# Rebalancing the gate and hidden staging buffers (SG, H) of the feed-forward stage across ScalarE, VectorE and GpSimd

A Trainium2 kernel in raw Bass, reviewed for correctness before it was run.

## The reference

~~~python
import numpy as np
import jax
import jax.numpy as jnp
def _softmax(x, axis=-1):
    return jax.nn.softmax(x, axis=axis)
def _gelu(x):
    return jax.nn.gelu(x, approximate=True)
def _silu(x):
    return jax.nn.silu(x)
def _sigmoid(x):
    return jax.nn.sigmoid(x)
def _layernorm(x, axis=-1, eps=1e-05):
    m = jnp.mean(x, axis=axis, keepdims=True)
    v = jnp.var(x, axis=axis, keepdims=True)
    return (x - m) / jnp.sqrt(v + eps)
def _scatter_add(tgt, idx, src, axis=0):
    return tgt.at[idx].add(src)
def _segment_sum(src, seg, n):
    return jax.ops.segment_sum(src, seg, n)
kernel_name = 'mk_macaron_d1_jaxref_r4_b8b996'
def setup_inputs(seed: int=0):
    np.random.seed(seed)
    _w = jnp.asarray
    def _L0_attn_setup():
        import jax, jax.numpy as jnp
        import numpy as np
        D_MODEL = 256
        D_STATE = 128
        D_CONV = 4
        EXPAND = 2
        DT_RANK = max(16, D_MODEL // 16)
        D_INNER = EXPAND * D_MODEL
        BATCH = 4
        SEQ = 1024
        key = jax.random.key(seed)
        ks = jax.random.split(key, 11)
        s = 0.02
        return {'x': jax.random.normal(ks[0], (BATCH, SEQ, D_MODEL), jnp.float32), 'in_proj_w': jax.random.normal(ks[1], (2 * D_INNER, D_MODEL), jnp.float32) * s, 'conv_w': jax.random.normal(ks[2], (D_INNER, 1, D_CONV), jnp.float32) * 0.2, 'conv_b': jax.random.normal(ks[3], (D_INNER,), jnp.float32) * 0.02, 'x_proj_w': jax.random.normal(ks[4], (DT_RANK + 2 * D_STATE, D_INNER), jnp.float32) * s, 'dt_proj_w': jax.random.normal(ks[5], (D_STATE, DT_RANK), jnp.float32), 'dt_proj_b': jax.random.uniform(ks[6], (D_STATE,), jnp.float32, -1.0, 1.0), 'A_log': -jnp.exp(jax.random.normal(ks[7], (D_STATE,), jnp.float32)) - 1.0, 'D': jax.random.normal(ks[8], (D_INNER,), jnp.float32) * 0.02, 'C_proj_w': jax.random.normal(ks[9], (D_INNER, D_STATE), jnp.float32) * s, 'out_proj_w': jax.random.normal(ks[10], (D_MODEL, D_INNER), jnp.float32) * s}
    _L0_attn_in = _L0_attn_setup()
    def _L0_ffn_setup():
        import jax, jax.numpy as jnp
        import numpy as np
        DIM = 256
        HIDDEN = 768
        SCALE = 1.0 / 127.0
        def _dequant(w_int, dtype):
            return w_int.astype(dtype) * jnp.asarray(SCALE, dtype)
        key = jax.random.key(seed)
        k_x, k_g, k_u, k_d = jax.random.split(key, 4)
        x = jax.random.normal(k_x, (4, 512, DIM), dtype=jnp.float32)
        w_gate = jax.random.randint(k_g, (HIDDEN, DIM), -127, 128, dtype=jnp.int32)
        w_up = jax.random.randint(k_u, (HIDDEN, DIM), -127, 128, dtype=jnp.int32)
        w_down = jax.random.randint(k_d, (DIM, HIDDEN), -127, 128, dtype=jnp.int32)
        return {'x': x, 'w_gate': w_gate, 'w_up': w_up, 'w_down': w_down}
    _L0_ffn_in = _L0_ffn_setup()
    _d = {'L0_attn_x': _L0_attn_in['x'], 'L0_attn_in_proj_w': _L0_attn_in['in_proj_w'], 'L0_attn_conv_w': _L0_attn_in['conv_w'], 'L0_attn_conv_b': _L0_attn_in['conv_b'], 'L0_attn_x_proj_w': _L0_attn_in['x_proj_w'], 'L0_attn_dt_proj_w': _L0_attn_in['dt_proj_w'], 'L0_attn_dt_proj_b': _L0_attn_in['dt_proj_b'], 'L0_attn_A_log': _L0_attn_in['A_log'], 'L0_attn_D': _L0_attn_in['D'], 'L0_attn_C_proj_w': _L0_attn_in['C_proj_w'], 'L0_attn_out_proj_w': _L0_attn_in['out_proj_w'], 'L0_ffn_w_gate': _L0_ffn_in['w_gate'], 'L0_ffn_w_up': _L0_ffn_in['w_up'], 'L0_ffn_w_down': _L0_ffn_in['w_down']}
    _x0 = _d['L0_attn_x']
    _d['L0_attn_x'] = jax.random.normal(jax.random.fold_in(jax.random.key(seed), 1), (2, 2048, 256), dtype=_x0.dtype)
    del _x0
    return _d
def reference(L0_attn_x, L0_attn_in_proj_w, L0_attn_conv_w, L0_attn_conv_b, L0_attn_x_proj_w, L0_attn_dt_proj_w, L0_attn_dt_proj_b, L0_attn_A_log, L0_attn_D, L0_attn_C_proj_w, L0_attn_out_proj_w, L0_ffn_w_gate, L0_ffn_w_up, L0_ffn_w_down):
    def _L0_attn_ref(x, in_proj_w, conv_w, conv_b, x_proj_w, dt_proj_w, dt_proj_b, A_log, D, C_proj_w, out_proj_w):
        import jax, jax.numpy as jnp
        import numpy as np
        D_MODEL = 256
        D_STATE = 128
        D_CONV = 4
        EXPAND = 2
        DT_RANK = max(16, D_MODEL // 16)
        D_INNER = EXPAND * D_MODEL
        BATCH = 4
        SEQ = 1024
        B, L, _ = x.shape
        xz = x @ in_proj_w.T
        x_in, z = jnp.split(xz, 2, axis=-1)
        xc = jnp.transpose(x_in, (0, 2, 1))
        xc = jax.lax.conv_general_dilated(xc, conv_w, window_strides=(1,), padding=[(D_CONV - 1, 0)], dimension_numbers=('NCH', 'OIH', 'NCH'), feature_group_count=D_INNER)
        xc = xc + conv_b[None, :, None]
        xc = jnp.transpose(xc, (0, 2, 1))
        ssm = xc @ x_proj_w.T
        dt_r, Bm, _Cm = jnp.split(ssm, [DT_RANK, DT_RANK + D_STATE], axis=-1)
        delta = jax.nn.softplus(dt_r @ dt_proj_w.T + dt_proj_b)
        delta = jnp.clip(delta, 0.001, 0.1)
        A = -jnp.exp(A_log)
        A_bar = jnp.exp(delta * A)
        A_safe = jnp.where(jnp.abs(A) > 1e-08, A, jnp.ones_like(A))
        B_bar = (A_bar - 1.0) / A_safe * Bm
        def step(h, ab_bb):
            ab, bb = ab_bb
            h = ab * h + bb
            return (h, h)
        a_t = jnp.transpose(A_bar, (1, 0, 2))
        b_t = jnp.transpose(B_bar, (1, 0, 2))
        h0 = jnp.zeros((B, D_STATE), x.dtype)
        _, hs = jax.lax.scan(step, h0, (a_t, b_t))
        y = jnp.einsum('lbn,dn->bld', hs, C_proj_w)
        y = y + xc * D
        out = y * jax.nn.silu(z) @ out_proj_w.T
        return out
    def _L0_ffn_ref(x, w_gate, w_up, w_down):
        import jax, jax.numpy as jnp
        import numpy as np
        DIM = 256
        HIDDEN = 768
        SCALE = 1.0 / 127.0
        def _dequant(w_int, dtype):
            return w_int.astype(dtype) * jnp.asarray(SCALE, dtype)
        wg = _dequant(w_gate, x.dtype)
        wu = _dequant(w_up, x.dtype)
        wd = _dequant(w_down, x.dtype)
        gate = jnp.einsum('bsd,hd->bsh', x, wg)
        up = jnp.einsum('bsd,hd->bsh', x, wu)
        h = jax.nn.silu(gate) * up
        return jnp.einsum('bsh,dh->bsd', h, wd)
    x = L0_attn_x
    x = x + 0.5 * _L0_ffn_ref(_layernorm(x, axis=-1), L0_ffn_w_gate, L0_ffn_w_up, L0_ffn_w_down)
    x = x + _L0_attn_ref(_layernorm(x, axis=-1), L0_attn_in_proj_w, L0_attn_conv_w, L0_attn_conv_b, L0_attn_x_proj_w, L0_attn_dt_proj_w, L0_attn_dt_proj_b, L0_attn_A_log, L0_attn_D, L0_attn_C_proj_w, L0_attn_out_proj_w)
    x = x + 0.5 * _L0_ffn_ref(_layernorm(x, axis=-1), L0_ffn_w_gate, L0_ffn_w_up, L0_ffn_w_down)
    return x
_drawn_inputs = setup_inputs
def setup_inputs(seed=0):
    import zlib
    import numpy as np
    out = dict(_drawn_inputs(seed))
    spreads = {}
    factors = {'L0_attn_in_proj_w': 8.0,
     'L0_attn_conv_w': 8.0,
     'L0_attn_conv_b': 8.0,
     'L0_attn_x_proj_w': 8.0,
     'L0_attn_dt_proj_w': 8.0,
     'L0_attn_dt_proj_b': 21.794,
     'L0_attn_A_log': 8.0,
     'L0_attn_D': 64.0,
     'L0_attn_C_proj_w': 8.0,
     'L0_attn_out_proj_w': 8.0}
    for name, (base, spread) in spreads.items():
        noise = np.random.default_rng([zlib.crc32(name.encode()), seed]).standard_normal(out[name].shape)
        drawn = base * np.exp(spread * noise) if base else spread * noise
        out[name] = jnp.asarray(drawn.astype(out[name].dtype))
    for name, factor in factors.items():
        out[name] = (out[name] * factor).astype(out[name].dtype)
    return out
~~~

## The kernel before

This version passed the check below.

Parts that the change does not touch are left out, as marked.

~~~python
from contextlib import ExitStack
import concourse.bass as bass
from concourse import mybir
P = 128
B, L, D = 2, 2048, 256
TILE = 512
NB = TILE // P
STEPS = L // TILE
KD = D // P
HID = 768
HC = HID // P
INNER = 512
IC = INNER // P
N = 128
RANK = 16
TAPS = 4
EPS = 1e-5
QUANT = 1.0 / 127.0
XS = 256.0
SMALL = 0.0625
F32, F16, BF16, I32 = mybir.dt.float32, mybir.dt.float16, mybir.dt.bfloat16, mybir.dt.int32
U32 = mybir.dt.uint32
ALU = mybir.AluOpType
ACT = mybir.ActivationFunctionType
AX = mybir.AxisListType
RING = 4
SSM_STEPS = 8
LAST = 2 * STEPS
def has(part, h):
    return {"A": -1 <= h <= LAST - 2, "B": 0 <= h <= LAST - 1, "C": 1 <= h <= LAST}[part]
ORDER = (("iz0", "B"), ("ix0", "B"), ("ix1", "B"), ("ix2", "B"), ("turn0", "C"), ("iz1", "B"), ("turn1", "C"),
# ... lines 32 to 39 left out
FIRST = (("fill", "g0", -1), ("fill", "u0", -1), ("fill", "g1", -1), ("fill", "u1", -1), ("count0", "", -1),
# ... lines 41 to 57 left out
FINAL = (("iz0", "B", 7), ("ix0", "B", 7), ("ix1", "B", 7), ("ix2", "B", 7), ("turn0", "C", 7),
# ... lines 59 to 70 left out
PARTS = [(w, j) for w in "gud" for j in range(HC // 2)]
FILLS = [part for what, part, h in FIRST if what == "fill"]
def plan():
    number, reader, count = {}, {}, dict.fromkeys(("norm", "turn", "split", "ffn", "token", "ring", "w_dve", "w_act"), 0)
    def take(family, part, h, n=1):
        number[family, part, h] = count[family]
# ... lines 77 to 79 left out
    for what, part, h in (*FIRST, *middle, *FINAL):
# ... lines 81 to 89 left out
        elif what[:-1] in ("gate", "up"):
            if what == "gate0":
                take("ffn", part, h)
                if part == "A" and h > 0:
                    take("norm", part, h)
                    take("split", part, h)
            reader[take("ring", what + part, h)] = ("h" if what[0] == "u" else "sg",
                                                    HC * number["ffn", part, h] + int(what[-1]) + 1)
        elif what[:-1] == "xp":
            reader[take("ring", what + part, h)] = ("pc", h + 1) if what == "xp0" else ("bm", h + 1)
# ... lines 100 to 102 left out
NUMBER, READER = plan()
class Half:
    def __init__(self, h):
        self.h = h
        self.b, self.f = h % 2, 1 - h % 2
    def has(self, part):
        return has(part, self.h)
    def number(self, family, part, more=0, back=0):
        return NUMBER[family, part, self.h - back] + more
    def index(self, more=0):
        return self.h + more
    def tile(self, part):
        return (self.h + 1) // 2 - (part == "C")
    def bank(self, what, part="B"):
        at = NUMBER["ring", what + part, self.h]
        return at % RING, at // RING + 1
    def before(self, what, part="B"):
        at = NUMBER["ring", what + part, self.h] - RING
        return READER[at] if at >= 0 else (None, 0)
def wait(eng, sem, value):
    if not isinstance(value, int) or value > 0:
        eng.wait_ge(sem, value)
def macaron(nc, x, in_w, conv_w, conv_b, xp_w, dt_w, dt_b, a_log, d_skip, c_w, out_w, wg, wu, wd, out):
    with ExitStack() as ctx:
        def sb(name, shape, dt=F32):
            return ctx.enter_context(nc.sbuf_tensor(name, shape, dt))
        def psum(name):
            return ctx.enter_context(nc.psum_tensor(name, [P, 512], F32))
        def sem(name):
            return ctx.enter_context(nc.semaphore(name))
        S2 = range(B)
        X = [sb(f"x{s}", [P, NB, D]) for s in S2]
        XPRE = [sb(f"xpre{s}", [P, NB, D]) for s in S2]
        XH = [sb(f"xh{s}", [P, KD, TILE], F16) for s in S2]
        XL = [sb(f"xl{s}", [P, KD, TILE], F16) for s in S2]
        HH = [sb(f"hh{s}", [P, HC, TILE], F16) for s in S2]
        HL = [sb(f"hl{s}", [P, HC, TILE], F16) for s in S2]
        XI = [sb(f"xi{s}", [P, IC, TILE + 4]) for s in S2]
        XC = [sb(f"xc{s}", [P, IC, TILE]) for s in S2]
        SZ = [sb(f"sz{s}", [P, IC, TILE]) for s in S2]
        YU = [sb(f"yu{s}", [P, IC, TILE]) for s in S2]
        HS = [sb(f"hs{s}", [P, TILE]) for s in S2]
        CARRY = sb("carry", [P, B])
        XN = sb("xn", [P, NB, D])
        XS16 = sb("xs16", [P, 2, NB, D], F16)
        XT = sb("xt", [P, 2, NB, KD, P], F16)
        XCH = sb("xch", [P, IC, TILE], F16)
        XCL = sb("xcl", [P, IC, TILE], F16)
        SG = sb("sg", [P, 2, TILE])
        H = sb("h", [P, 3, TILE])
        SP = sb("sp", [P, TILE])
        DL = sb("dl", [P, TILE])
        DA = sb("da", [P, TILE])
        EX = sb("ex", [P, TILE])
        BM = sb("bm", [P, TILE])
        SER = sb("ser", [P, TILE])
        AB = SP
        BB = sb("bb", [P, TILE])
        ST, MV, MN, VO, VI, VE, RS = ({k: sb(f"{name}_{k}", [P, NB, *w]) for k in ("A", "Bnext", "C")}
                                      for name, w in (("st", [6]), ("mv", [3]), ("mn", []), ("vo", []),
                                                      ("vi", []), ("ve", []), ("rs", [])))
        NEGH = sb("negh", [P, NB])
        IDN = sb("idn", [P, P])
        WG2, WG3, WU2, WU3 = (sb(n, [P, KD, HID], BF16) for n in ("wg2", "wg3", "wu2", "wu3"))
        WD2, WD3 = (sb(n, [P, HC, D], BF16) for n in ("wd2", "wd3"))
        WG = sb("wg", [P, KD, HID], BF16)
        WU = sb("wu", [P, KD, HID], BF16)
        WD = sb("wd", [P, HC, D], BF16)
        WIH = sb("wih", [P, KD, 2 * INNER], F16)
        WIL = sb("wil", [P, KD, 2 * INNER], F16)
        WXH = [sb(f"wxh{n}", [P, IC, N], F16) for n in range(2)]
        WXL = [sb(f"wxl{n}", [P, IC, N], F16) for n in range(2)]
        WC = sb("wc", [P, INNER])
        WO = sb("wo", [P, IC, D])
        CW = sb("cw", [P, IC, TAPS])
        CB = sb("cb", [P, IC])
        DS = sb("ds", [P, IC])
        DTB = sb("dtb", [P, 1])
        AL = sb("al", [P, 1])
        A = sb("a", [P, 1])
        NM = sb("nm", [P, 1], I32)
        IA = sb("ia", [P, 1])
        ONE = sb("one", [P, 1])
        SPARE = sb("spare", [1, 5])
        NSM = sb("nsm", [P, 1])
        NA = sb("na", [P, 1])
        WMX = sb("wmx", [P, 2 * HC + KD])
        GUD = slice(0, 2 * HC), slice(2 * HC, 2 * HC + KD)
        OVER = sb("over", [P, 2 * HC + KD])
        FLAG = sb("flag", [1, 2], I32)
        ER = sb("er", [P, 1])
        EK = sb("ek", [P, 1])
        EY = sb("ey", [P, 1])
        E2 = sb("e2", [P, 1], I32)
        HSC = sb("hsc", [P, HC])
        HSM = sb("hsm", [P, HC])
        HSI = sb("hsi", [P, HC])
        RMX = sb("rmx", [P, 2 * IC])
        RSC = sb("rsc", [P, 2 * IC])
        RIV = sb("riv", [P, 2 * IC])
        RW3 = sb("rw3", [P, IC])
        XSC = sb("xsc", [P, 1])
        CBA = sb("cba", [P, IC])
        XCB = sb("xcb", [P, IC])
        XM = sb("xm", [P, 1])
        XMB = BB[:, 0:P]
        XRM = sb("xrm", [P, 2])
        XRS = sb("xrs", [P, 2])
        XRI = sb("xri", [P, 2])
        DTN = sb("dtn", [P, RANK])
        XPD = DL[0:RANK, :]
        DTT = DA[0:RANK, 0:N]
        NGI = HH[0][:, :, :].bitcast(I32).rearrange("p c (u f) -> p (c u) f", f=D)
        NUI = HL[0][:, :, :].bitcast(I32).rearrange("p c (u f) -> p (c u) f", f=D)
        NDI = HH[1][:, :, :].bitcast(I32).rearrange("p c t -> p (c t)").rearrange("p (a h) -> p a h", h=HID)
        NG = SZ[0][:, 0:3, :].rearrange("p c (u f) -> p (c u) f", f=D)
        NU = SZ[1][:, 0:3, :].rearrange("p c (u f) -> p (c u) f", f=D)
        ND = YU[0][:, 0:3, :].rearrange("p c t -> p (c t)").rearrange("p (a h) -> p a h", h=HID)
        NI = XC[0][:, :, :].rearrange("p c (u f) -> p (c u) f", f=D)
        NIS = XC[1][:, :, :].rearrange("p c (u f) -> p (c u) f", f=D)
        NX = YU[1][:, 0, :]
        NXS = YU[0][:, 3, :]
        NTS = SZ[0][:, 3, :]
        NC = YU[1][:, 1, :].rearrange("p (m n) -> p m n", n=N)
        NO = YU[1][:, 2:4, :]
# ... lines 228 to 259 left out
        d_full = [sem(f"d_full{j}") for j in range(2)]
        sg_ready, h_ready, hh_ready, hl_ready = sem("sg_ready"), sem("h_ready"), sem("hh_ready"), sem("hl_ready")
        xi_ready, xi_free, conv_step = sem("xi_ready"), sem("xi_free"), sem("conv_step")
        xc_begun = sem("xc_begun")
# ... lines 264 to 268 left out
        def xrows(s, t):
            return x[s, bass.ds(t * TILE, TILE), :].rearrange("(b p) d -> p b d", p=P)
        def orows(s, t):
            return out[s, bass.ds(t * TILE, TILE), :].rearrange("(b p) d -> p b d", p=P)
        block = ctx.enter_context(nc.Block())
        @block.sync
        def _(sp):
# ... lines 276 to 282 left out
            sp.dma_start(NX, xp_w[RANK:RANK + N, :]).then_inc(ld["x"], 16)
            sp.dma_start(XPD, xp_w[0:RANK, :]).then_inc(ld["dt"], 16)
            sp.dma_start(DTN[:, :], dt_w).then_inc(ld["dt"], 16)
            sp.dma_start(CW[:, :, :], conv_w.rearrange("(m p) o k -> p m (o k)", p=P)).then_inc(ld["small"], 16)
            sp.dma_start(CB[:, :], conv_b.rearrange("(m p) -> p m", p=P), allow_slow_non_contiguous=True).then_inc(ld["small"], 16)
            sp.dma_start(DS[:, :], d_skip.rearrange("(m p) -> p m", p=P), allow_slow_non_contiguous=True).then_inc(ld["small"], 16)
            sp.dma_start(DTB[:, :], dt_b.rearrange("(p o) -> p o", o=1)).then_inc(ld["small"], 16)
            sp.dma_start(AL[:, :], a_log.rearrange("(p o) -> p o", o=1)).then_inc(ld["small"], 16)
            sp.dma_start(NC, c_w.rearrange("(m p) n -> p m n", p=P)).then_inc(ld["c"], 16)
            sp.dma_start(NO, out_w.rearrange("(a p) i -> p a i", p=P)).then_inc(ld["o"], 16)
            def half(g):
                if g.has("A") and g.h > 0:
                    sp.wait_ge(res_done, 2 * g.number("token", "A", back=2) + 2)
                    sp.dma_start(XPRE[g.f][:, :, :], xrows(g.f, g.tile("A"))).then_inc(ld_x[g.f], 16)
                if g.has("A") and g.h > 0:
                    if g.h > 1:
                        sp.wait_ge(h_ready, HC * g.number("ffn", "A", back=1) + HC)
                    for n, split in enumerate((s_hi, s_lo)):
                        sp.wait_ge(split, 2 * g.number("split", "A") + 2)
                        sp.dma_start_transpose(XT[:, n, :, :, :].rearrange("p b k t -> p (b k) t"),
                                               XS16[:, n, :, :].rearrange("p b d -> p (b d)")).then_inc(turned[n], 16)
                if g.has("C"):
                    for j in range(2):
                        blocks = slice(2 * j, 2 * j + 2)
                        sp.wait_ge(res_done, 2 * g.number("token", "C") + j + 1)
                        sp.dma_start(orows(g.f, g.tile("C"))[:, blocks, :], X[g.f][:, blocks, :])\
                            .then_inc(st_y[g.f], 16)
            for h in range(1, LAST + 1):
                half(Half(h))
            for s in S2:
                sp.wait_ge(st_y[s], 32 * STEPS)
        @block.gpsimd
        def _(pool):
            pool.memset(IDN[:, :], 0.0).then_inc(idn_zero, 1)
            pool.wait_ge(idn_zero, 1)
            pool.affine_select(out=IDN[:, :], in_=IDN[:, :], compare_op=ALU.not_equal, fill=1.0, base=0,
                               pattern=[[-1, P]], channel_multiplier=1).then_inc(idn_ready, 1)
            pool.memset(NEGH[:, :], -0.5).then_inc(negh_ready, 1)
            def root(g, k):
                pool.wait_ge(ln_step, 4 * g.number("norm", k) + 4)
                pool.tensor_tensor(RS[k][:, :], VE[k][:, :], NEGH[:, 0:NB], ALU.pow).then_inc(rs_ready, 1)
            def cast_down():
                pool.wait_ge(ld["d"], 16)
                pool.tensor_copy(ND, NDI).then_inc(cast_d, 1)
            def hidden_low(g, k, chunks=range(HC)):
                for c in chunks:
                    pool.wait_ge(hh_ready, HC * g.number("ffn", k) + c + 1)
                    j = (HC * NUMBER["ffn", k, g.h] + c) % 3
                    pool.tensor_tensor(HL[g.f][:, c, :], H[:, j, :], HH[g.f][:, c, :], ALU.subtract)\
                        .then_inc(hl_ready, 1)
            def conv_low(g, chunks):
                for m in chunks:
                    pool.wait_ge(xch_ready, IC * g.index() + m + 1)
                    pool.tensor_tensor(XCL[:, m, :], XC[g.b][:, m, :], XCH[:, m, :], ALU.subtract)\
                        .then_inc(xcl_ready, 1)
            def gate_y(g, chunks):
                for m in chunks:
                    pool.wait_ge(sz_ready, IC * g.index() + m + 1)
                    pool.wait_ge(yu_half, IC * g.index() + m + 1)
                    pool.tensor_tensor(YU[g.b][:, m, :], YU[g.b][:, m, :], SZ[g.b][:, m, :], ALU.mult)\
                        .then_inc(yu_ready, 1)
            def half(g):
                B, C, A = g.has("B"), g.has("C"), g.has("A")
                ahead, prior = Half(g.h + 1), Half(g.h - 1)
                if C:
                    root(g, "C")
                if A and g.h > 0:
                    root(g, "A")
                if B:
                    conv_low(g, (0,))
                if C:
                    hidden_low(g, "C", (0,))
                if B:
                    conv_low(g, (1,))
                if C:
                    hidden_low(g, "C", (1, 2))
                if B:
                    conv_low(g, (2, 3))
                if C:
                    hidden_low(g, "C", (3, 4, 5))
                if A:
                    hidden_low(g, "A", (0, 1, 2, 3, 4, 5))
                if B:
                    gate_y(g, (0, 1, 2, 3))
                if A:
                    root(g, "Bnext")
            before, start, late, last = Half(-1), Half(0), Half(LAST - 1), Half(LAST)
            pool.wait_ge(negh_ready, 1)
            root(before, "A")
            root(start, "A")
            hidden_low(before, "A", (0,))
            cast_down()
            hidden_low(before, "A", (1, 2, 3, 4, 5))
            root(before, "Bnext")
            conv_low(start, (0, 1, 2, 3))
# ... lines 378 to 393 left out
        def _(act):
# ... lines 395 to 401 left out
            def cast(w, j):
                nat, ints, load, done = (NG, NGI, ld_g, cast_g) if w == "g" else (NU, NUI, ld_u, cast_u)
                act.wait_ge(load[j], 16)
                act.activation(nat[:, 2 * j:2 * j + 2, :], ints[:, 2 * j:2 * j + 2, :], ACT.Copy).then_inc(done, 1)
            def filled(what):
                at = NUMBER["ring", what, -1]
                act.wait_ge(q_full[at % RING], at // RING + 1)
                return q[at % RING]
            def fill(what):
                w, j = what[0], int(what[1])
                bank = filled(what)
                pair = bank[:, :].rearrange("p (k h) -> p k h", k=2)
                if w in "gu":
                    act.activation((WG if w == "g" else WU)[:, :, 2 * P * j:2 * P * (j + 1)], pair, ACT.Copy)\
                        .then_inc(w_act, 1)
                elif w == "d":
                    act.wait_ge(const_ready, 1)
                    act.activation(WD[:, 2 * j, :], bank[:, 0:D], ACT.Copy, scale=HSI[:, 2 * j:2 * j + 1])
                    act.activation(WD[:, 2 * j + 1, :], bank[:, D:2 * D], ACT.Copy,
                                   scale=HSI[:, 2 * j + 1:2 * j + 2]).then_inc(w_act, 1)
                elif w == "i":
                    act.activation(WIH[:, j // 2, 512 * (j % 2):512 * (j % 2 + 1)], bank[:, :], ACT.Copy)\
                        .then_inc(w_hi, 1)
                elif w in "xt":
                    act.activation(WXH[int(w == "t")][:, :, :].rearrange("p k n -> p (k n)"), bank[:, :], ACT.Copy)\
                        .then_inc(w_hi, 1)
                elif w == "c":
                    act.activation(WC[:, :], bank[:, :], ACT.Copy).then_inc(w_act, 1)
                else:
                    act.activation(WO[:, 2 * j:2 * j + 2, :], pair, ACT.Copy).then_inc(w_act, 1)
            def copy_rank():
                act.wait_ge(dt_turned, 1)
                act.activation(DTT, tp[0][0:RANK, 0:N], ACT.Copy).then_inc(dtt_ready, 1)
            def scale_x(n):
                act.wait_ge(xrow_ready, n + 1)
                if n == 0:
                    act.activation(NXS, NX, ACT.Copy, scale=XRS[:, 0:1]).then_inc(x_scaled, 1)
                else:
                    act.activation(NTS, filled("dt0")[:, :], ACT.Copy, scale=XRS[:, 1:2]).then_inc(w_act, 1)
            def scale_row(c):
                act.wait_ge(rows_ready, 1)
                act.activation(NIS[:, c, :], NI[:, c, :], ACT.Copy, scale=RSC[:, c:c + 1]).then_inc(in_scaled, 1)
            def norm_hi(g, k, halves=range(KD)):
                for kc in halves:
                    act.wait_ge(t_full[kc], g.number("turn", k) + 1)
                    act.activation(XH[g.f][:, kc, :], tp[kc][:, :], ACT.Copy, scale=XS).then_inc(t_hi[kc], 1)
            def split_hi(g, halves):
                for j in halves:
                    act.wait_ge(xn_ready, 2 * g.number("norm", "A") + j + 1)
                    if j == 0:
                        wait(act, turned[0], 16 * g.number("split", "A"))
                    act.activation(XS16[:, 0, 2 * j:2 * j + 2, :], XN[:, 2 * j:2 * j + 2, :], ACT.Copy, scale=XS)\
                        .then_inc(s_hi, 1)
            def gate(g, k, chunks):
                first = HC * NUMBER["ffn", k, g.h]
                for c in chunks:
                    bank, uses = g.bank(f"gate{c}", k)
                    act.wait_ge(q_full[bank], uses)
                    wait(act, h_ready, HC * g.number("ffn", k) + c - 1)
                    act.activation(SG[:, (first + c) % 2, :], q[bank][:, :], ACT.Silu, scale=QUANT / XS)\
                        .then_inc(sg_ready, 1)
            def hidden_high(g, k, chunks):
                first = HC * NUMBER["ffn", k, g.h]
                for c in chunks:
                    act.wait_ge(h_ready, HC * g.number("ffn", k) + c + 1)
                    act.activation(HH[g.f][:, c, :], H[:, (first + c) % 3, :], ACT.Copy).then_inc(hh_ready, 1)
            def conv_begin(g, chunks):
                if g.h == 0:
                    act.wait_ge(const_ready, 2)
                wait(act, yu_half, IC * g.index(-1))
                for m in chunks:
                    bank, uses = g.bank(f"ix{m}")
                    act.wait_ge(q_full[bank], uses)
                    act.activation(XC[g.b][:, m, :], q[bank][:, :], ACT.Identity, bias=CB[:, m:m + 1],
                                   scale=RW3[:, m:m + 1]).then_inc(xc_begun, 1)
            def conv_in(g, chunks):
                wait(act, xi_free, g.index(-1))
                for m in chunks:
                    bank, uses = g.bank(f"ix{m}")
                    act.wait_ge(q_full[bank], uses)
                    act.activation(XI[g.b][:, m, TAPS - 1:TAPS - 1 + TILE], q[bank][:, :], ACT.Copy,
                                   scale=RIV[:, m:m + 1]).then_inc(xi_ready, 1)
            def conv_high(g, chunks):
                for m in chunks:
                    act.wait_ge(conv_step, (TAPS - 1) * (IC * g.index() + m + 1))
                    act.activation(XCH[:, m, :], XC[g.b][:, m, :], ACT.Copy).then_inc(xch_ready, 1)
            def silu_z(g, chunks):
                wait(act, yu_ready, IC * g.index(-1))
                for m in chunks:
                    bank, uses = g.bank(f"iz{m}")
                    act.wait_ge(q_full[bank], uses)
                    act.activation(SZ[g.b][:, m, :], q[bank][:, :], ACT.Silu,
                                   scale=RIV[:, IC + m:IC + m + 1]).then_inc(sz_ready, 1)
            def softplus_exp(g):
                if g.h == 0:
                    act.wait_ge(unscale_ready, 1)
                act.wait_ge(pc_ready, g.index(1))
                act.activation(SP[:, :], SP[:, :], ACT.Exp, scale=XRI[:, 1:2]).then_inc(ep_ready, 1)
            def softplus_log(g):
                act.wait_ge(ep_ready, g.index(1))
                act.activation(SP[:, :], SP[:, :], ACT.Ln, bias=ONE[:, 0:1]).then_inc(sp_ready, 1)
            def decay_relu(g):
                if g.h == 0:
                    act.wait_ge(const_ready, 3)
                act.wait_ge(ssm_step, SSM_STEPS * g.index() + 1)
                act.activation(EX[:, :], DL[:, :], ACT.Relu, bias=NSM[:, 0:1], scale=NA[:, 0:1])\
                    .then_inc(ex_ready, 1)
            def decay_exp(g):
                act.wait_ge(ex_ready, 2 * g.index() + 1)
                act.activation(EX[:, :], EX[:, :], ACT.Exp, scale=-1.0).then_inc(ex_ready, 1)
            def input_in(g):
                bank, uses = g.bank("xp1")
                act.wait_ge(q_full[bank], uses)
                act.activation(BM[:, :], q[bank][:, :], ACT.Copy, scale=IA[:, 0:1]).then_inc(bm_ready, 1)
            def half(g):
                B, C, A = g.has("B"), g.has("C"), g.has("A")
# ... lines 518 to 716 left out
        def _(dve):
# ... lines 718 to 720 left out
            def stats(g, k, blocks):
                if k == "A":
                    dve.wait_ge(ld_x[g.f], 16 * g.tile("A") + 16)
# ... lines 724 to 734 left out
                dve.tensor_tensor(MV[k][:, :, 0], ST[k][:, :, 1], ST[k][:, :, 4], ALU.add)
                dve.tensor_tensor(MV[k][:, :, 1], ST[k][:, :, 1], ST[k][:, :, 4], ALU.subtract)
                dve.tensor_tensor(MV[k][:, :, 2], ST[k][:, :, 2], ST[k][:, :, 5], ALU.add).then_inc(ln_step, 1)
                dve.wait_ge(ln_step, at + 2)
                dve.tensor_scalar(MN[k][:, :], MV[k][:, :, 0], 0.5, None, ALU.mult)
                dve.scalar_tensor_tensor(out=VO[k][:, :], in0=MV[k][:, :, 1], scalar=0.25, in1=MV[k][:, :, 1],
                                         op0=ALU.mult, op1=ALU.mult)
                dve.tensor_scalar(VI[k][:, :], MV[k][:, :, 2], 1.0 / D, EPS, ALU.mult, ALU.add)\
                    .then_inc(ln_step, 1)
                dve.wait_ge(ln_step, at + 3)
                dve.tensor_tensor(VE[k][:, :], VO[k][:, :], VI[k][:, :], ALU.add).then_inc(ln_step, 1)
            def normalize(g, k, blocks=range(NB)):
                src = XPRE[g.f] if k == "A" else X[g.f]
                if blocks[0] == 0:
                    if k == "A" and g.h > 0:
                        dve.wait_ge(t_full[KD - 1], g.number("turn", "C", 1))
                    else:
                        wait(dve, t_full[KD - 1], g.number("turn", k))
                    if k == "Bnext" and g.h > 0:
                        dve.wait_ge(s_hi, 2 * g.number("split", "A", 1))
                    dve.wait_ge(rs_ready, g.number("norm", k, 1))
                for b in blocks:
                    ins = dve.tensor_scalar(XN[:, b, :], src[:, b, :], MN[k][:, b:b + 1],
                                            RS[k][:, b:b + 1], ALU.subtract, ALU.mult)
                    if b % 2:
                        ins.then_inc(xn_ready, 1)
            def norm_lo(g, k, halves=range(KD)):
                for kc in halves:
                    dve.wait_ge(t_hi[kc], g.number("turn", k, 1))
                    dve.scalar_tensor_tensor(out=XL[g.f][:, kc, :], in0=tp[kc][:, :], scalar=XS,
                                             in1=XH[g.f][:, kc, :], op0=ALU.mult, op1=ALU.subtract)\
                        .then_inc(t_lo[kc], 1)
            def split_lo(g, halves):
                for j in halves:
                    dve.wait_ge(s_hi, 2 * g.number("split", "A") + j + 1)
                    if j == 0:
                        wait(dve, turned[1], 16 * g.number("split", "A"))
                    dve.scalar_tensor_tensor(out=XS16[:, 1, 2 * j:2 * j + 2, :], in0=XN[:, 2 * j:2 * j + 2, :],
                                             scalar=XS, in1=XS16[:, 0, 2 * j:2 * j + 2, :],
                                             op0=ALU.mult, op1=ALU.subtract).then_inc(s_lo, 1)
            def hidden(g, k, chunks):
                for c in chunks:
                    n = HC * g.number("ffn", k) + c
                    first = HC * NUMBER["ffn", k, g.h] + c
                    bank, uses = g.bank(f"up{c}", k)
                    dve.wait_ge(q_full[bank], uses)
                    dve.wait_ge(sg_ready, n + 1)
                    wait(dve, hl_ready, n - 2)
                    dve.scalar_tensor_tensor(out=H[:, first % 3, :], in0=SG[:, first % 2, :],
                                             scalar=HSM[:, c:c + 1], in1=q[bank][:, :],
                                             op0=ALU.mult, op1=ALU.mult).then_inc(h_ready, 1)
            def residual(g, k, j):
                s = g.b if k == "B" else g.f
                if k == "A":
                    wait(dve, st_y[s], 32 * g.tile("A"))
                dve.wait_ge(d_full[j], g.number("token", k, 1))
                src = XPRE[s] if k == "A" else X[s]
                dve.scalar_tensor_tensor(
                    out=X[s][:, 2 * j:2 * j + 2, :], in0=dp[j][:, :].rearrange("p (b d) -> p b d", d=D),
                    scalar=1.0 if k == "B" else 0.5 * QUANT, in1=src[:, 2 * j:2 * j + 2, :],
                    op0=ALU.mult, op1=ALU.add).then_inc(res_done, 1)
            def conv(g, m, taps):
                s = g.b
                for k in taps:
                    if k == TAPS - 2:
                        dve.wait_ge(xc_begun, IC * g.index() + m + 1)
                        dve.wait_ge(xi_ready, IC * g.index() + m + 1)
                    else:
                        dve.wait_ge(conv_step, (TAPS - 1) * (IC * g.index() + m) + TAPS - 2 - k)
                    dve.scalar_tensor_tensor(out=XC[s][:, m, :], in0=XI[s][:, m, k:k + TILE],
                                             scalar=CW[:, m, k:k + 1], in1=XC[s][:, m, :],
                                             op0=ALU.mult, op1=ALU.add).then_inc(conv_step, 1)
            def halo(g):
                s = g.b
                dve.wait_ge(conv_step, (TAPS - 1) * IC * g.index(1))
                dve.tensor_copy(XI[s][:, :, 0:TAPS - 1], XI[s][:, :, TILE:TILE + TAPS - 1]).then_inc(xi_free, 1)
            def delta_in(g):
                bank, uses = g.bank("xp0")
                dve.wait_ge(q_full[bank], uses)
                dve.tensor_scalar(SP[:, :], q[bank][:, :], DTB[:, 0:1], 0.0, ALU.add, ALU.min)\
                    .then_inc(pc_ready, 1)
            def delta(g):
                dve.wait_ge(sp_ready, g.index(1))
                dve.tensor_scalar(DL[:, :], SP[:, :], 0.001, 0.1, ALU.max, ALU.min).then_inc(ssm_step, 1)
                dve.wait_ge(ssm_step, SSM_STEPS * g.index() + 1)
                dve.tensor_scalar(DA[:, :], DL[:, :], A[:, 0:1], -SMALL, ALU.mult, ALU.max).then_inc(ssm_step, 1)
            def series(g, terms):
                at = SSM_STEPS * g.index()
                for n in terms:
                    dve.wait_ge(ssm_step, at + 2 + n)
                    if n < 3:
                        dve.scalar_tensor_tensor(out=SER[:, :], in0=(SER if n else DA)[:, :], scalar=(4.0, 12.0, 24.0)[n],
                                                 in1=DA[:, :], op0=ALU.add, op1=ALU.mult).then_inc(ssm_step, 1)
                    else:
                        dve.tensor_scalar(SER[:, :], SER[:, :], 1.0 / 24.0, 1.0, ALU.mult, ALU.add)\
                            .then_inc(ssm_step, 1)
# ... lines 831 to 840 left out
            def scan(g):
                s = g.b
                dve.wait_ge(ssm_step, SSM_STEPS * g.index(1))
                wait(dve, carried, g.index())
                dve.tensor_tensor_scan(HS[s][:, :], AB[:, :], BB[:, :], CARRY[:, s:s + 1],
                                       ALU.mult, ALU.add).then_inc(hs_ready, 1)
            def carry(g):
                s = g.b
                dve.wait_ge(hs_ready, g.index(1))
                dve.tensor_copy(CARRY[:, s:s + 1], HS[s][:, TILE - 1:TILE]).then_inc(carried, 1)
            def skip_y(g, chunks):
                for m in chunks:
# ... lines 853 to 932 left out
            def in_proj_low(n):
                j = (0, 2, 1, 3)[n]
                at = NUMBER["ring", f"i{j}", -1]
                cols = slice(512 * (j % 2), 512 * (j % 2 + 1))
                dve.wait_ge(w_hi, n + 1)
                dve.tensor_tensor(WIL[:, j // 2, cols], q[at % RING][:, :], WIH[:, j // 2, cols], ALU.subtract)\
                    .then_inc(w_dve, 1)
            def x_proj_low(n):
                at = NUMBER["ring", ("x0", "t0")[n], -1]
                dve.wait_ge(w_hi, IC + n + 1)
                high, low = (w[n][:, :, :].rearrange("p k n -> p (k n)") for w in (WXH, WXL))
# ... lines 944 to 966 left out
            def x_proj_scale(n):
# ... lines 968 to 970 left out
                else:
                    at = NUMBER["ring", "dt0", -1]
                    dve.wait_ge(q_full[at % RING], at // RING + 1)
                    rows = q[at % RING][:, :]
# ... lines 975 to 1016 left out
            def half(g):
                B, C, A = g.has("B"), g.has("C"), g.has("A")
# ... lines 1019 to 1250 left out
        def _(pe):
            pe.wait_ge(idn_ready, 1)
            def turn(dst, src, ident=None):
                return pe.transpose(dst, src, IDN[:, :] if ident is None else ident)
            readers = {"sg": sg_ready, "h": h_ready, "bm": bm_ready, "pc": pc_ready, "ix": xi_ready,
                       "iz": sz_ready, "cp": yu_half, "w_act": w_act, "w_dve": w_dve}
            def turn_weights(bank, w, j):
# ... lines 1258 to 1269 left out
            def fill(what):
# ... lines 1271 to 1274 left out
                pe.wait_ge(*loaded[w])
                at = NUMBER["ring", what, -1]
                if at >= RING:
                    who, count = READER[at - RING]
# ... lines 1279 to 1310 left out
            def turn_norm(g, k, part):
                if part == 0:
                    for kc in range(KD):
                        wait(pe, t_lo[kc], g.number("turn", k))
                pe.wait_ge(xn_ready, 2 * g.number("norm", k) + part + 1)
                for b in (2 * part, 2 * part + 1):
# ... lines 1317 to 1367 left out
            def onto_tokens(g, k, j, terms, more=(), blocks=(0, 1), waits={}):
                if blocks[0] == 0:
                    wait(pe, res_done, 2 * g.number("token", k) + j - 1)
                for b in blocks:
                    tok = slice(P * (2 * j + b), P * (2 * j + b + 1))
# ... lines 1373 to 1377 left out
            def down(g, k, j, blocks):
                n = HC * g.number("ffn", k)
                waits = {c: (hh_ready, n + c + 1) for c in range(HC)} | \
                    {HC + c: (hl_ready, n + c + 1) for c in range(HC)}
                onto_tokens(g, k, j, [(a[g.f], c, WD) for a in (HH, HL) for c in range(HC)],
                            [(a[g.f], c, w) for a, w in ((HH, WD2), (HH, WD3), (HL, WD2)) for c in range(HC)],
                            blocks=blocks, waits=waits)
            def out_proj(g, j, blocks):
# ... lines 1386 to 1424 left out
_INS = ['L0_attn_x', 'L0_attn_in_proj_w', 'L0_attn_conv_w', 'L0_attn_conv_b', 'L0_attn_x_proj_w',
        'L0_attn_dt_proj_w', 'L0_attn_dt_proj_b', 'L0_attn_A_log', 'L0_attn_D', 'L0_attn_C_proj_w',
        'L0_attn_out_proj_w', 'L0_ffn_w_gate', 'L0_ffn_w_up', 'L0_ffn_w_down']
_OUTS = [((B, L, D), 'float32')]
def kernel(**inputs):
# ... lines 1430 to 1435 left out
    for name in _INS:
        a = _np.ascontiguousarray(inputs[name])
        arrays[f"in_{name}_dram"] = a
        args.append(nc.dram_tensor(f"in_{name}_dram", a.shape, _mybir.dt.from_np(a.dtype), kind="ExternalInput").ap())
    for i, (shape, dtype) in enumerate(_OUTS):
        dt = _mybir.dt.from_np(_np.dtype(dtype))
        args.append(nc.dram_tensor(f"out_{i}_dram", shape, dt, kind="ExternalOutput").ap())
# ... lines 1443 to 1447 left out
~~~

## The change

The feed-forward stage stages SiLU(gate) in `SG` and the gated product in `H` before the product is split into high and low fp16 halves. The change moves one 512-column slot from `H` to `SG`, so SBUF use stays the same. ScalarE may then run one chunk further ahead of VectorE with its gates. `H` becomes a two-slot rotation, and its three users and the slot-reuse wait follow.

~~~diff
--- before.py
+++ after.py
@@ -147,10 +147,10 @@
         XS16 = sb("xs16", [P, 2, NB, D], F16)
         XT = sb("xt", [P, 2, NB, KD, P], F16)
         XCH = sb("xch", [P, IC, TILE], F16)
         XCL = sb("xcl", [P, IC, TILE], F16)
-        SG = sb("sg", [P, 2, TILE])
-        H = sb("h", [P, 3, TILE])
+        SG = sb("sg", [P, 3, TILE])
+        H = sb("h", [P, 2, TILE])
         SP = sb("sp", [P, TILE])
         DL = sb("dl", [P, TILE])
         DA = sb("da", [P, TILE])
         EX = sb("ex", [P, TILE])
@@ -326,9 +326,9 @@
                 pool.tensor_copy(ND, NDI).then_inc(cast_d, 1)
             def hidden_low(g, k, chunks=range(HC)):
                 for c in chunks:
                     pool.wait_ge(hh_ready, HC * g.number("ffn", k) + c + 1)
-                    j = (HC * NUMBER["ffn", k, g.h] + c) % 3
+                    j = (HC * NUMBER["ffn", k, g.h] + c) % 2
                     pool.tensor_tensor(HL[g.f][:, c, :], H[:, j, :], HH[g.f][:, c, :], ALU.subtract)\
                         .then_inc(hl_ready, 1)
             def conv_low(g, chunks):
                 for m in chunks:
@@ -456,16 +456,16 @@
                 first = HC * NUMBER["ffn", k, g.h]
                 for c in chunks:
                     bank, uses = g.bank(f"gate{c}", k)
                     act.wait_ge(q_full[bank], uses)
-                    wait(act, h_ready, HC * g.number("ffn", k) + c - 1)
+                    wait(act, h_ready, HC * g.number("ffn", k) + c - 2)
                     act.activation(SG[:, (first + c) % 2, :], q[bank][:, :], ACT.Silu, scale=QUANT / XS)\
                         .then_inc(sg_ready, 1)
             def hidden_high(g, k, chunks):
                 first = HC * NUMBER["ffn", k, g.h]
                 for c in chunks:
                     act.wait_ge(h_ready, HC * g.number("ffn", k) + c + 1)
-                    act.activation(HH[g.f][:, c, :], H[:, (first + c) % 3, :], ACT.Copy).then_inc(hh_ready, 1)
+                    act.activation(HH[g.f][:, c, :], H[:, (first + c) % 2, :], ACT.Copy).then_inc(hh_ready, 1)
             def conv_begin(g, chunks):
                 if g.h == 0:
                     act.wait_ge(const_ready, 2)
                 wait(act, yu_half, IC * g.index(-1))
@@ -778,10 +778,10 @@
                     first = HC * NUMBER["ffn", k, g.h] + c
                     bank, uses = g.bank(f"up{c}", k)
                     dve.wait_ge(q_full[bank], uses)
                     dve.wait_ge(sg_ready, n + 1)
-                    wait(dve, hl_ready, n - 2)
-                    dve.scalar_tensor_tensor(out=H[:, first % 3, :], in0=SG[:, first % 2, :],
+                    wait(dve, hl_ready, n - 1)
+                    dve.scalar_tensor_tensor(out=H[:, first % 2, :], in0=SG[:, first % 2, :],
                                              scalar=HSM[:, c:c + 1], in1=q[bank][:, :],
                                              op0=ALU.mult, op1=ALU.mult).then_inc(h_ready, 1)
             def residual(g, k, j):
                 s = g.b if k == "B" else g.f
~~~

## The check

The check is the build for the chip, then a run in the instruction-level simulator with its race detector on. The run must end, and the outputs must be finite and agree with the reference within bounds. The ways it can end:

A. it passes
B. a data race: two accesses to the same memory (SBUF, PSUM or DRAM) that nothing orders, a PSUM bank conflict among them
C. a semaphore race: a wait that different increments can meet, or an increment or clear that is not ordered with a wait and can change what the wait sees
D. deadlock or hang: instructions wait on each other for ever, whether the build finds the cycle, the simulator stops, or the run times out
E. NaN or inf turns up in an output or on the way
F. wrong values: finite, but they differ from the reference by more than the check allows
G. a read of memory that was never written or still holds another tile's data, or an access out of bounds
H. the build refuses the kernel: no space, an operand or instruction that the hardware rules do not allow, or a check of the builder such as low-precision accumulation
I. the chip stops the program with an error

## The review, before the run

Let n be the running chunk number, `HC * number("ffn", k) + c`. Half(-1) part A has n = 0 to 5.

**H, now two slots.**
- VectorE writes `H[:, first % 2, :]`. ScalarE reads it in `hidden_high` and GpSimd reads it in `hidden_low`; both now index `% 2` with the same n.
- Reuse is guarded by `wait(dve, hl_ready, n - 1)`, so low parts 0..n-2 are finished. The previous owner of slot n%2 is chunk n-2, so GpSimd's read is closed.
- `hidden_low` chunk n-2 runs only after `hh_ready` reaches n-1, so ScalarE's read of the same slot is closed through it.
- The readers wait on `h_ready` n+1 and `hh_ready` n+1, which are unchanged.

**H, risk of deadlock.**
- Chunk n on VectorE now needs low part n-2, where it used to need n-3.
- Along ScalarE alone, gate n used to need hidden n-2, which needed low part n-5. It now needs hidden n-3, which also needs low part n-5, so that cycle is no tighter.
- On GpSimd, C's low parts 1 and 2 sit behind `conv_low(g, (1,))`, and parts 3 to 5 sit behind `conv_low(g, (2, 3))`.
- C's chunk 3 therefore needs conv chunk 1 first on VectorE, and C's chunk 5 needs conv chunks 2 and 3 first. A VectorE order that matches GpSimd's satisfies this. VectorE's order is not shown, so some risk remains.

**SG, declared with three slots.**
- ScalarE writes `SG[:, (first + c) % 2, :]` and VectorE reads `in0=SG[:, first % 2, :]`. Both indices still rotate over two slots, so the third slot is never used.
- The reuse wait was loosened to `wait(act, h_ready, HC * g.number("ffn", k) + c - 2)`. A count of n-2 proves hidden 0..n-3 finished.
- The last reader of slot n%2 is hidden n-2, which needs a count of n-1. The wait is one short.
- With n = 2, gate 2 writes slot 0 and the wait value is 0, so `wait` emits nothing. Hidden 0 may still be reading slot 0.
- With n = 3, the wait is `h_ready >= 1`, which proves hidden 0, while slot 1 belongs to hidden 1.

**Whether anything else orders gate n after hidden n-2.**
- `sg_ready` orders the read after the write, not the next write after the read.
- The PSUM ring has four banks. In a run of gate, up, gate, up, gate n takes the bank of gate n-2, whose reader is `sg`, ScalarE itself. The preceding up n-1 takes the bank of up n-3, which proves only `h_ready >= n-2`. The ring is one short as well.
- Other ring entries in between could strengthen this, but the last half has part C alone, so its gates and ups have no B or A entries among them.
- `hidden_high` n-2 placed before gate n on ScalarE would supply `h_ready >= n-1` by program order. That order is not shown. It would have to hold in every half and across the C to A boundary.

If gate n does run early, hidden n-2 multiplies its up chunk by a later gate. The race detector should report the unordered write before the values are compared.

**Checked and found safe.**
- Space: 3+2 slots of [P, 512] fp32 replace 2+3, so SBUF use is unchanged.
- Bounds: indices 0 and 1 lie inside both tensors.
- Counts: no increment was added or removed, so `sg_ready`, `h_ready`, `hh_ready` and `hl_ready` totals stand, and SyncE's wait on `h_ready` is unaffected.
- PSUM: banks are still guarded by `q_full` and `READER`.
- Uninitialised reads: each slot is written before it is read, through `sg_ready` n+1 and `h_ready` n+1.
- Numerics, dtypes and operand rules are unchanged, and GpSimd still touches only SBUF.

The least trusted place is the `SG` rotation in `gate`: a wait for three slots with an index over two.

A 0.17, B 0.70, C 0.01, D 0.06, E 0.01, F 0.03, G 0.01, H 0.01, I 0.00

Forecast: B.

## The result

The version failed with a data race.

~~~text
RaceCondition: Single-core race (core 0)
WRITE(sg) without proper synchronization with prior op READ(sg) which is DVE instruction #62, but this WRITE is only synchronized with DVE instructions through #61.
Prior Instruction I-1812 : DVE TensorScalarPtr wait:S[hl_ready]>=1 out=[dt.float32@h_set:[[1024, 128], [1, 512]]] in=[dt.float32@sg_set:[[1536, 128], [1, 512]], dt.float32@hsm_set+2:[[6, 128], [1, 1]], dt.float32@q0_set:[[512, 128], [1, 512]]] op0=AluOpType.mult reverse0=False op1=AluOpType.mult reverse1=False apply_transpose=False is_tensor_scalar_addr=False is_scalar_tensor_tensor=True is_tensor_tensor_scan=False negate_second_output=False  update:S[h_ready]++1
Current Instruction I-611 : ACT Activation wait:S[h_ready]>=2 out=[dt.float32@sg_set:[[1536, 128], [1, 512]]] in=[dt.float32@q2_set:[[512, 128], [1, 512]], 0, 0.00003075787401574803, 0] func=ActivationFunctionType.Silu  update:S[sg_ready]++1
~~~

## The repair

A later version passed the same check. Against the failing version:

~~~diff
--- before.py
+++ after.py
@@ -452,19 +452,19 @@
                         wait(act, turned[0], 16 * g.number("split", "A"))
                     act.activation(XS16[:, 0, 2 * j:2 * j + 2, :], XN[:, 2 * j:2 * j + 2, :], ACT.Copy, scale=XS)\
                         .then_inc(s_hi, 1)
             def gate(g, k, chunks):
                 first = HC * NUMBER["ffn", k, g.h]
                 for c in chunks:
                     bank, uses = g.bank(f"gate{c}", k)
                     act.wait_ge(q_full[bank], uses)
                     wait(act, h_ready, HC * g.number("ffn", k) + c - 2)
-                    act.activation(SG[:, (first + c) % 2, :], q[bank][:, :], ACT.Silu, scale=QUANT / XS)\
+                    act.activation(SG[:, (first + c) % 3, :], q[bank][:, :], ACT.Silu, scale=QUANT / XS)\
                         .then_inc(sg_ready, 1)
             def hidden_high(g, k, chunks):
                 first = HC * NUMBER["ffn", k, g.h]
                 for c in chunks:
                     act.wait_ge(h_ready, HC * g.number("ffn", k) + c + 1)
                     act.activation(HH[g.f][:, c, :], H[:, (first + c) % 2, :], ACT.Copy).then_inc(hh_ready, 1)
             def conv_begin(g, chunks):
                 if g.h == 0:
                     act.wait_ge(const_ready, 2)
@@ -774,19 +774,19 @@
                                              op0=ALU.mult, op1=ALU.subtract).then_inc(s_lo, 1)
             def hidden(g, k, chunks):
                 for c in chunks:
                     n = HC * g.number("ffn", k) + c
                     first = HC * NUMBER["ffn", k, g.h] + c
                     bank, uses = g.bank(f"up{c}", k)
                     dve.wait_ge(q_full[bank], uses)
                     dve.wait_ge(sg_ready, n + 1)
                     wait(dve, hl_ready, n - 1)
-                    dve.scalar_tensor_tensor(out=H[:, first % 2, :], in0=SG[:, first % 2, :],
+                    dve.scalar_tensor_tensor(out=H[:, first % 2, :], in0=SG[:, first % 3, :],
                                              scalar=HSM[:, c:c + 1], in1=q[bank][:, :],
                                              op0=ALU.mult, op1=ALU.mult).then_inc(h_ready, 1)
             def residual(g, k, j):
                 s = g.b if k == "B" else g.f
                 if k == "A":
                     wait(dve, st_y[s], 32 * g.tile("A"))
                 dve.wait_ge(d_full[j], g.number("token", k, 1))
                 src = XPRE[s] if k == "A" else X[s]
                 dve.scalar_tensor_tensor(
~~~

## Which parts matter

Each of these was run through the same check:

- only the part of the repair at lines 461 to 461 (from `act.activation(SG[:, (first + c) % 2, :], q[bank][:, :], ACT.Silu, sca`) of the failing version: failed with a data race ("RaceCondition: Single-core race (core 0) / READ(sg) without proper synchronization with prior op WRITE(sg) which is Activation instruction #24, but this READ is only synchronized with Activation instructions through #22. / Prior Instruction I-602 : ACT Activation wait:S[h_ready]>=1 out=[dt.float32@sg_set:[[1536, 128], [1, 512]]] in=[dt.float32@q3_set:[[512, 128], [1, 512]], 0, 0.00003075787401574803, 0] func=ActivationFunctionType.Silu  update:S[sg_ready]++1")
- only the part of the repair at lines 783 to 783 (from `dve.scalar_tensor_tensor(out=H[:, first % 2, :], in0=SG[:, first % 2, `) of the failing version: read memory that it had not written, or went out of bounds ("RuntimeError: Attempt to read data for sbuf tensor sg (id: 34) accessed memory that's uninitialized")

## Why

**The fault.** The change gave `SG` three slots and loosened ScalarE's reuse wait to match: `wait(act, h_ready, HC * g.number("ffn", k) + c - 2)`. It left both `SG` indices at two: `SG[:, (first + c) % 2, :]` in `gate` and `in0=SG[:, first % 2, :]` in `hidden`.

Let n be the running chunk. Under `% 2`, the last reader of the slot that gate n overwrites is hidden n-2. Proving that hidden finished takes `h_ready >= n-1`. The code asks for n-2, which proves only hidden 0..n-3.

**The reported pair.** Its numbers identify both trips.
- The prior instruction waits for `hl_ready>=1`. With `wait(dve, hl_ready, n - 1)`, n is 2. It reads `hsm_set+2`, so c is 2 as well and this is the first FFN group. It reads slot 0 of `sg`.
- The current instruction waits for `h_ready>=2`. With n - 2 = 2, it is gate 4. It writes slot 0.

Gate 4 needs `h_ready >= 3` before it may overwrite what hidden 2 reads, and it waits for 2. That agrees with the tool's "DVE instruction #62" against "through #61". In the earlier version the same gate waited for n - 1 = 3.

**No other path orders the pair.** The detector's verdict means that neither the PSUM ring nor ScalarE's program order supplied the missing count. Up 2 used `q0` and gate 4 uses `q2`, so up 2 is not an earlier use of gate 4's own bank.

**The repair.** Both changed lines put `SG` on `% 3`. Gate n then overwrites the slot of hidden n-3, and `h_ready >= n-2` proves exactly that hidden finished. Gate 4 writes slot 1, last read by hidden 1, and `h_ready >= 2` covers it. This cures the fault: reuse distance and wait agree again. HC is 6, a multiple of 3, so the slot is c % 3 in every group.

**The part runs show that the two lines work only as a pair.**
- With only `gate` on `% 3`, the named write waits for `h_ready>=1`, so it is gate 3, now in slot 0. The conflicting read is not printed. Hidden 0 finishes before gate 3, and hidden 4 waits for `sg_ready` 5, which covers gate 3. In that group only hidden 2 is left: it still reads slot 0, after `sg_ready` 3, which proves only gates 0 to 2. It would also read the wrong slot, because gate 2 wrote slot 2.
- With only `hidden` on `% 3`, ScalarE never writes slot 2. A hidden with c % 3 = 2 reads it, and the run stopped on uninitialized `sg`. By count the first such hidden is chunk 2, though the message names no instruction.

**What has nothing to do with it.** The two-slot `H` rotation, its three `% 2` indices and `wait(dve, hl_ready, n - 1)` all stand unchanged in the version that passed. They neither raced nor deadlocked there.

Restoring `c - 1` in `gate` and keeping `% 2` should also order the slots, but would waste the third one. That is not run.

**Not settled.** Gates 2 and 3 have the same short wait, and the evidence does not show why gate 4 is the one reported. The run stopped at the race, so it is also not shown whether the values would have been wrong.

## On a chip

It can do harm on a chip: the Trainium skill's "Trainium Architecture — The Big Picture" says that engines run in parallel and that unsynchronised access to the same memory is a real hazard. By the code, gate 4 could overwrite slot 0 before or while hidden 2 reads it, giving wrong products with nothing in the code to report it. No run shows whether real timing would let gate 4 get that far ahead.

## The review in hindsight

The review was right, in letter and in cause. The deciding step was counting what the wait proves against who last read the slot: "The last reader of slot n%2 is hidden n-2, which needs a count of n-1. The wait is one short." The reported pair, gate 4 against hidden 2 with `h_ready>=2`, is that arithmetic. Closing `H` separately was also right, since those lines survive in the version that passed.

Two supporting steps were weaker. It modelled the ring as "a run of gate, up, gate, up". The messages put gate 3 in `q3` and gate 4 in `q2`, while strict alternation would set them two banks apart. It then leaned on the last half, where part C is alone, but the reported race lies in the first FFN group. The ring order is left out above, so this was not readable, and the conclusion did not depend on it.

The trips it worked, n = 2 and n = 3, are not the reported one.

## What to carry to other kernels

When the depth of a rotating buffer changes, check four things together: the declared slots, the writer's index, the reader's index and the count in the reuse wait. With depth d, the writer of item n must wait until every reader of item n-d has finished; take d from the index in the code, not from the declared shape. Changing the index on one side alone is no fix: here it gave a new race one way and a read of unwritten memory the other.
